# A change to a kernel

A Trainium2 kernel in Tile for eight cores. Each change is traced through the code before it is run; then its result is given, and at the end why.

## The inputs

From the reference program:

~~~python
kernel_name = 'mk_vit_tower_postln_d1_tok_img256_r4_887709'
~~~

The reference program's inputs, by name, type and shape, before any split over the cores:

~~~text
x: bfloat16 [4, 64, 128, 64]
L0_tok_W: bfloat16 [64, 1152]
L0_attn_Wq: bfloat16 [64, 64]
L0_attn_bq: bfloat16 [64]
L0_attn_Wk: bfloat16 [64, 64]
L0_attn_bk: bfloat16 [64]
L0_attn_Wv: bfloat16 [64, 64]
L0_attn_bv: bfloat16 [64]
L0_ffn_Wq_pk: bfloat16 [64, 512]
L0_ffn_pk_keys: bfloat16 [2, 64, 8, 32]
L0_ffn_Wq: bfloat16 [64, 512]
L0_ffn_keys_table: bfloat16 [32768, 64]
L0_ffn_values_table: bfloat16 [32768, 64]
L0_ffn_Wo: bfloat16 [512, 64]
~~~

## The kernel

This version passes the check below.

~~~python
import numpy as np
import ml_dtypes
import concourse.bass as bass
from concourse import mybir
DT = mybir.dt
A = mybir.AluOpType
AF = mybir.ActivationFunctionType
AX = mybir.AxisListType
F32, F16, BF = DT.float32, DT.float16, DT.bfloat16
NEG = -1e30
EPS_SEL = 2.0 ** -10
CUT = 40.0
ALL = ("core_a", "core_b", "hbm")
RG = [list(range(8))]
def input_shard_spec():
    return {
        "x": (("core_a", "core_b"), None, None, None),
        "L0_ffn_pk_keys": (None, None, ALL, None),
        "L0_ffn_Wq": (None, ALL),
        "L0_ffn_keys_table": (ALL, None),
        "L0_ffn_values_table": (ALL, None),
        "L0_ffn_Wo": (ALL, None),
    }
def _consts():
    k = np.arange(9)[:, None]
    p = np.arange(16)[None]
    ang = 2 * np.pi * k * p / 16
    dft = np.concatenate([np.cos(ang), -np.sin(ang)]) / 4.0
    dft[np.abs(dft) < 1e-12] = 0.0
    i = np.arange(128)
    ident = np.eye(128, dtype=np.float32)
    m_qk = np.where(i[None, :] <= i[:, None], 0.0, NEG)
    m_kq = np.where(i[:, None] <= i[None, :], 0.0, NEG)
    sq = np.concatenate([ident, m_qk, m_kq], axis=1).astype(ml_dtypes.bfloat16)
    off = np.stack([np.full(128, NEG), np.zeros(128)]).astype(np.float32)
    return dft.astype(np.float16), sq, off
def kernel(tc, ins, outs):
    nc = tc.nc
    V, S, G, PE = nc.vector, nc.scalar, nc.gpsimd, nc.tensor
    dft_np, sq_np, off_np = _consts()
    dft_d = nc.inline_tensor(dft_np, name="c_dft")
    sq_d = nc.inline_tensor(sq_np, name="c_sq")
    off_d = nc.inline_tensor(off_np, name="c_off")
    pid = nc.partition_id()
    half = pid % 2
    from contextlib import ExitStack
    with ExitStack() as st:
        cp = st.enter_context(tc.tile_pool(name="const", bufs=1))
        wp = st.enter_context(tc.tile_pool(name="work", bufs=2))
        psx = st.enter_context(tc.tile_pool(name="psx", bufs=2, space=bass.MemoryType.PSUM))
        psm = st.enter_context(tc.tile_pool(name="psm", bufs=2, space=bass.MemoryType.PSUM))
        psk = st.enter_context(tc.tile_pool(name="psk", bufs=1, space=bass.MemoryType.PSUM))
        pso = st.enter_context(tc.tile_pool(name="pso", bufs=1, space=bass.MemoryType.PSUM))
        def ptile(name):
            return psm.tile([128, 512], F32, name=name, tag="m")
        xf = cp.tile([128, 72, 64], BF, name="xf")
        wtok = cp.tile([18, 64, 2, 64], BF, name="wtok")
        dft = cp.tile([18, 16], F16, name="dft")
        x = ins["x"]
        nc.sync.dma_start(out=wtok[:, :, 0, :], in_=ins["L0_tok_W"].rearrange("d (q c) -> q d c", c=64))
        nc.scalar.dma_start(out=dft[:], in_=dft_d[:, :])
        nc.sync.dma_start(out=xf[0:64, :, :], in_=x[0, :, 0:72, :])
        nc.sync.dma_start(out=xf[64:128, 0:64, :], in_=x[0, :, 64:128, :])
        sq = cp.tile([128, 384], BF, name="sq")
        nc.scalar.dma_start(out=sq[:], in_=sq_d[:, :])
        ident, m_qk, m_kq = sq[:, 0:128], sq[:, 128:256], sq[:, 256:384]
        wqa = cp.tile([128, 64], BF, name="wqa")
        wka = cp.tile([128, 64], BF, name="wka")
        wva = cp.tile([128, 65], BF, name="wva")
        for t in (wqa, wka, wva):
            V.memset(t[:], 0.0)
        V.memset(wva[64:65, 64:65], 1.0)
        for t, w, b in ((wqa, "Wq", "bq"), (wka, "Wk", "bk"), (wva, "Wv", "bv")):
            nc.scalar.dma_start(out=t[0:64, 0:64], in_=ins["L0_attn_" + w][:, :])
        for t, w, b in ((wqa, "Wq", "bq"), (wka, "Wk", "bk"), (wva, "Wv", "bv")):
            nc.sync.dma_start(out=t[64:65, 0:64], in_=ins["L0_attn_" + b][:].unsqueeze(0))
        kin = cp.tile([128, 64], BF, name="kin")
        V.memset(kin[:], 0.0)
        for p in range(2):
            nc.sync.dma_start(out=kin[64 * p:64 * p + 64, 32 * p:32 * p + 32],
                              in_=ins["L0_ffn_pk_keys"][p, :, 0, :])
        offv = cp.tile([128, 1], F32, name="offv")
        nc.sync.dma_start(out=offv[:], in_=off_d[bass.ds(half, 1), :].rearrange("a p -> p a"))
        wx = cp.tile([64, 128], BF, name="wx")
        for p in range(2):
            nc.sync.dma_start(out=wx[:, p * 32:p * 32 + 32],
                              in_=ins["L0_ffn_Wq_pk"][:, bass.ds(pid * 32 + p * 256, 32)])
        nc.sync.dma_start(out=wx[:, 64:128], in_=ins["L0_ffn_Wq"][:, :])
        wo = cp.tile([128, 64], BF, name="wo")
        V.memset(wo[64:128, :], 0.0)
        nc.sync.dma_start(out=wo[0:64, :], in_=ins["L0_ffn_Wo"][:, :])
        tab = cp.tile([128, 32, 128], BF, name="tab")
        nc.sync.dma_start(out=tab[:, :, 0:64], in_=ins["L0_ffn_values_table"].rearrange("(c p) d -> p c d", p=128))
        nc.sync.dma_start(out=tab[:, :, 64:128], in_=ins["L0_ffn_keys_table"].rearrange("(c p) d -> p c d", p=128))
        wz = cp.tile([128, 512], BF, name="wz")
        V.memset(wz[:], 0.0)
        ones = cp.tile([128, 128], BF, name="ones")
        V.memset(ones[:], 1.0)
        act0 = cp.tile([128, 1], F32, name="act0")
        S.activation(act0[:], wz[:, 0:1], AF.Exp)
        ps_w = ptile("ps_w")
        for i in range(16):
            PE.matmul(ps_w[:], wz[:, 0:128], wz[:], start=True, stop=True)
        h0s = cp.tile([128, 1024], F16, name="h0s")
        V.memset(h0s[64:128, :], 0.0)
        V.memset(h0s[64:65, :], 1.0)
        q1 = cp.tile([128, 512], F16, name="q1")
        V.memset(q1[64:128, :], 0.0)
        k1 = cp.tile([128, 1024], F16, name="k1")
        V.memset(k1[64:128, :], 0.0)
        V.memset(k1[64:65, :], 1.0)
        neghalf = cp.tile([128, 4], F32, name="neghalf")
        G.memset(neghalf[:], -0.5)
        kaug = cp.tile([128, 64, 64], BF, name="kaug")
        kaf = kaug[:].rearrange("q a b -> q (a b)")
        G.memset(kaf[64:128, :], 0.0)
        G.memset(kaf[64:66, :], 1.0)
        qg = [cp.tile([128, 512], F16, name=f"qg{i}") for i in range(3)]
        for t in qg:
            G.memset(t[64:128, :], 0.0)
        vt = [cp.tile([128, 512], F16, name=f"vt{i}") for i in range(2)]
        for t in vt:
            G.memset(t[64:128, :], 0.0)
        qa = cp.tile([128, 4096], F16, name="qa")
        kx = cp.tile([128, 4096], F16, name="kx")
        vwa = cp.tile([128, 32, 65], F16, name="vwa")
        ps_m = psx.tile([128, 64, 16], F32, name="ps_m", tag="x")
        for g in range(4):
            gs = slice(g * 16, g * 16 + 16)
            V.tensor_copy(wtok[:, gs, 1, :], wtok[:, gs, 0, :])
            for d in range(g * 16, g * 16 + 16):
                PE.matmul(ps_m[:, d, :], wtok[:, d, :, :].rearrange("q u c -> q (u c)"), dft[:],
                          start=True, stop=True)
        m16 = cp.tile([128, 16, 64], F16, name="m16")
        psm_v = ps_m[:].rearrange("q d p -> q p d")
        S.copy(m16[:, 0:8, :], psm_v[:, 0:8, :])
        V.tensor_copy(m16[:, 8:16, :], psm_v[:, 8:16, :])
        V.tensor_copy(xf[64:128, 64:72, :], xf[64:128, 63:64, :].broadcast_to([64, 8, 64]))
        xv = xf[:].rearrange("q (n p) v -> q n p v", p=8)
        ps_l, ps_u = ptile("ps_l"), ptile("ps_u")
        for p in range(16):
            n0, pp = (0, p) if p < 8 else (1, p - 8)
            for u, ps in ((0, ps_l), (1, ps_u)):
                PE.matmul(ps[0:64, :], m16[64 * u:64 * u + 64, p, :],
                          xv[64 * u:64 * u + 64, n0:n0 + 8, pp, :].rearrange("q n v -> q v n"),
                          start=(p == 0), stop=(p == 15))
        h0v = h0s[0:64, :].rearrange("q (h v n) -> q h v n", h=2, n=16)
        for hf in range(2):
            vs = bass.ds(half * 32, 32) if hf == 0 else bass.ds(32 - half * 32, 32)
            for u, ps in ((0, ps_l), (1, ps_u)):
                src = ps[0:64, :].rearrange("q (v n) -> q v n", n=8)[:, vs, :]
                dst = h0v[:, hf, :, 8 * u:8 * u + 8]
                V.tensor_copy(dst, src)
        ps = ptile("ps_kt")
        PE.matmul(ps[0:64, 0:128], kin[:], ident, start=True, stop=True)
        kbd = cp.tile([128, 128], BF, name="kbd")
        G.memset(kbd[:], 0.0)
        S.copy(kbd[0:64, :], ps[0:64, 0:128])
        G.tensor_copy(kaug[0:32, :, :], kbd[0:32, 0:64].unsqueeze(1).broadcast_to([32, 64, 64]))
        G.tensor_copy(kaug[32:64, :, :], kbd[32:64, 64:128].unsqueeze(2).broadcast_to([32, 64, 64]))
        G.memset(qa[0:64, :], 0.0)
        G.memset(kx[0:64, :], 0.0)
        G.memset(kx[0:1, :], 1.0)
        G.memset(vwa[:, :, 64:65], 1.0)
        ps = ptile("ps_q")
        PE.matmul(ps[0:64, :], wqa[:], h0s[:, 0:512], start=True, stop=True)
        S.mul(q1[0:64, :], ps[0:64, :], 0.125)
        ps = psx.tile([128, 2, 512], F32, name="ps_k", tag="x")
        for i in range(2):
            PE.matmul(ps[0:64, i, :], wka[:], h0s[:, i * 512:i * 512 + 512], start=True, stop=True)
        V.tensor_copy(k1[0:64, 0:512], ps[0:64, 0, :])
        S.copy(k1[0:64, 512:1024], ps[0:64, 1, :])
        v1 = cp.tile([128, 8, 65], F16, name="v1")
        h0t = cp.tile([128, 4, 64], F32, name="h0t")
        def to_row(nmx, row):
            ps = ptile("ps_row")
            p0 = 64 if row is None else 0
            for i in range(4):
                PE.matmul(ps[p0:p0 + 1, i * 128:i * 128 + 128], nmx[:, i:i + 1], ident, start=True, stop=True)
            return ps[p0:p0 + 1, :]
        mx = cp.tile([128, 4, 2], F32, name="mx1")
        for i in range(4):
            w = (i + 1) * 128
            ps = psx.tile([128, 2, 512], F32, name="ps_s", tag="x")
            PE.matmul(ps[:, 0, w - 128:w], ident, m_qk, start=True, stop=True)
            PE.matmul(ps[:, 0, 0:w], q1[:, i * 128:i * 128 + 128], k1[:, 0:w], start=False, stop=True, skip_group_check=True)
            PE.matmul(ps[:, 1, :], q1[:, i * 128:i * 128 + 128], k1[:, 512:1024], start=True, stop=True)
            V.tensor_reduce(mx[:, i, 0:1], ps[:, 0, 0:w], axis=AX.X, op=A.max)
            V.tensor_reduce(mx[:, i, 1:2], ps[:, 1, :], axis=AX.X, op=A.max)
        for g in range(2):
            ps = ptile("ps_v")
            pv = ps[:, 0:260].rearrange("q (a b) -> q a b", b=65)
            for i in range(4):
                t = g * 4 + i
                PE.matmul(pv[:, i, :], h0s[:, t * 128:t * 128 + 128], wva[:], start=True, stop=True)
            S.copy(v1[:, g * 4:g * 4 + 4, :], pv)
        ps = ptile("ps_h0t")
        ph = ps[:, 0:256].rearrange("q (a b) -> q a b", b=64)
        for i in range(4):
            PE.matmul(ph[:, i, :], h0s[0:64, i * 128:i * 128 + 128], ident[0:64, 0:64], start=True, stop=True)
        S.copy(h0t[:], ph)
        mxo = cp.tile([128, 4], F32, name="mxo1")
        V.scalar_tensor_tensor(out=mxo[:], in0=mx[:, :, 1], scalar=offv[:, 0:1], in1=mx[:, :, 0], op0=A.add, op1=A.max)
        nmx = cp.tile([128, 4], BF, name="nmx1")
        V.tensor_scalar(nmx[:], mxo[:], -1.0, None, A.mult)
        row = to_row(nmx, None)
        S.copy(q1[64:65, :], row)
        po = pso.tile([128, 4, 65], F32, name="po1", tag="o")
        pts = []
        def pv1(kb):
            lo, pt = pts[kb]
            for i in range(lo // 128, 4):
                PE.matmul(po[:, i, :], pt[:, i * 128:i * 128 + 128], v1[:, kb, :],
                          start=(kb == 0 and i == 0), stop=True, skip_group_check=True)
        for kb in range(8):
            lo = kb * 128 if kb < 4 else 0
            ps = ptile("ps_st")
            if kb < 4:
                PE.matmul(ps[:, lo:lo + 128], ident, m_kq, start=True, stop=True)
            PE.matmul(ps[:, lo:512], k1[:, kb * 128:kb * 128 + 128], q1[:, lo:512], start=(kb >= 4), stop=True, skip_group_check=True)
            pt = wp.tile([128, 512], F16, name="pt", tag="pt", bufs=4)
            S.activation(pt[:, lo:512], ps[:, lo:512], AF.Exp, bias=(0.0 if kb < 4 else offv[:, 0:1]))
            pts.append((lo, pt))
            if kb:
                pv1(kb - 1)
        pv1(7)
        def layernorm(z, out_of):
            st6 = wp.tile([128, 4, 6], F32, name="st6", tag="st6", bufs=1)
            mv = wp.tile([128, 4, 2], F32, name="mv", tag="mv", bufs=1)
            rstd = wp.tile([128, 4], F32, name="rstd", tag="rstd", bufs=1)
            for i in range(4):
                V.bn_stats(st6[:, i, :], z[:, i, :])
            for i in range(4):
                V.bn_aggr(mv[:, i, :], st6[:, i, :])
            V.tensor_scalar(rstd[:], mv[:, :, 1], 1e-5, None, A.add)
            G.tensor_tensor(out=rstd[:], in0=rstd[:], in1=neghalf[:], op=A.pow)
            for i in range(4):
                V.tensor_scalar(out_of(i), z[:, i, :], mv[:, i, 0:1], rstd[:, i:i + 1], A.subtract, A.mult)
        rs = cp.tile([128, 4], F32, name="rs1")
        V.reciprocal(rs[:], po[:, :, 64])
        z1 = cp.tile([128, 4, 64], F32, name="z1")
        for i in range(4):
            V.scalar_tensor_tensor(out=z1[:, i, :], in0=po[:, i, 0:64], scalar=rs[:, i:i + 1], in1=h0t[:, i, :],
                                   op0=A.mult, op1=A.add)
        h16 = cp.tile([128, 4, 64], F16, name="h16")
        layernorm(z1[:], lambda i: h16[:, i, :])
        ht = cp.tile([64, 512], F16, name="ht")
        ps = ptile("ps_ht")
        for i in range(4):
            PE.matmul(ps[0:64, i * 128:i * 128 + 128], h16[:, i, :], ident, start=True, stop=True)
        V.tensor_copy(ht[:], ps[0:64, :])
        hall = cp.tile([64, 8, 512], F16, name="hall")
        with tc.collective(replica_groups=RG, shared_outs=[hall[:]], sems=1) as cc:
            (recv,) = cc.sems
            cc.remote_dma_broadcast_einops(hall[:], ht[:], remote_sem=recv, repeat="R p f -> S p R f")
            cc.wait_inc(recv, 16, acquire=[hall[:]])
        part = cp.tile([128, 8, 256], F16, name="part")
        V.tensor_scalar(wx[:, 64:128], wx[:, 64:128], 0.125, None, A.mult)
        rzs = {}
        def front(r):
            qr = qg[r % 3]
            ps = ptile("ps_qp")
            PE.matmul(ps[:], wx[:], hall[:, r, :], start=True, stop=True)
            yield
            S.copy(qr[0:64, :], ps[0:64, :])
            S.copy(qa[64:128, r * 512:r * 512 + 512], ps[64:128, :])
            yield
            ps = ptile("ps_s2")
            sv = ps[:].rearrange("q (a b) -> q a b", b=128)
            for i in range(4):
                PE.matmul(sv[:, i, :], qr[:, i * 128:i * 128 + 128], kbd[:], start=True, stop=True)
            yield
            t16 = wp.tile([128, 4, 2, 16], F32, name="t16", tag="t16")
            for i in range(4):
                for p in range(2):
                    src = sv[:, i, p * 64:p * 64 + 64]
                    s2 = wp.tile([128, 64], F32, name="s2", tag="s2", bufs=4)
                    V.max(t16[:, i, p, 0:8], src)
                    V.match_replace(s2[:], in_to_replace=t16[:, i, p, 0:8], in_values=src, imm_value=-3e38)
                    V.max(t16[:, i, p, 8:16], s2[:])
                yield
            cand = wp.tile([128, 4, 50], F32, name="cand", tag="cand")
            off = 0
            for r0 in range(8):
                L = 16 // (r0 + 1)
                V.tensor_tensor(out=cand[:, :, off:off + L], in0=t16[:, :, 1, 0:L],
                                in1=t16[:, :, 0, r0:r0 + 1].broadcast_to([128, 4, L]), op=A.add)
                off += L
            V.tensor_tensor(out=cand[:, :, off:off + 8], in0=t16[:, :, 0, 8:16],
                            in1=t16[:, :, 1, 0:1].broadcast_to([128, 4, 8]), op=A.add)
            yield
            f16_ = wp.tile([128, 4, 16], F32, name="f16_", tag="f16_")
            for i in range(4):
                c2 = wp.tile([128, 50], F32, name="c2", tag="c2", bufs=4)
                V.max(f16_[:, i, 0:8], cand[:, i, :])
                V.match_replace(c2[:], in_to_replace=f16_[:, i, 0:8], in_values=cand[:, i, :], imm_value=-3e38)
                V.max(f16_[:, i, 8:16], c2[:])
                if i % 2:
                    yield
            cc_ = wp.tile([128, 4], F32, name="cc_", tag="cc_")
            chl = wp.tile([128, 4, 2], F16, name="chl", tag="chl")
            V.scalar_tensor_tensor(out=cc_[:], in0=f16_[:, :, 0], scalar=EPS_SEL - CUT, in1=f16_[:, :, 15],
                                   op0=A.add, op1=A.max)
            V.tensor_scalar(cc_[:], cc_[:], -1.0, EPS_SEL, A.mult, A.add)
            V.tensor_copy(chl[:, :, 0], cc_[:])
            V.tensor_tensor(out=chl[:, :, 1], in0=cc_[:], in1=chl[:, :, 0], op=A.subtract)
            ps = ptile("ps_c")
            for i in range(4):
                PE.matmul(ps[64:66, i * 128:i * 128 + 128], chl[:, i, :], ident, start=True, stop=True)
            V.tensor_tensor(out=f16_[:], in0=f16_[:], in1=cc_[:].unsqueeze(2).broadcast_to([128, 4, 16]), op=A.add)
            yield
            S.copy(qr[64:66, :], ps[64:66, :])
            ez = wp.tile([128, 4, 16], BF, name="ez", tag="ez")
            S.activation(ez[:], f16_[:], AF.Exp)
            yield
            rz = wp.tile([128, 4], F32, name="rz", tag="rz")
            V.tensor_reduce(rz[:], ez[:], axis=AX.X, op=A.add)
            V.reciprocal(rz[:], rz[:])
            rzh = wp.tile([128, 2, 4], BF, name="rzh", tag="rzh")
            V.tensor_copy(rzh[:, 0, :], rz[:])
            V.tensor_tensor(out=rzh[:, 1, :], in0=rz[:], in1=rzh[:, 0, :], op=A.subtract)
            rzb = wp.tile([128, 2, 4, 128], BF, name="rzb", tag="rzb")
            G.tensor_copy(rzb[:], rzh[:].unsqueeze(3).broadcast_to([128, 2, 4, 128]))
            rzs[r] = rzb
            yield
        def finish_kv(r, kv):
            rzb = rzs.pop(r)
            psz = ptile("ps_z")
            for i in range(4):
                for h in range(2):
                    PE.matmul(psz[:, i * 128:i * 128 + 128], rzb[:, h, i, :], ident, start=(h == 0), stop=(h == 1))
            zb = wp.tile([128, 512], F32, name="zb", tag="zb")
            S.copy(zb[:], psz[:])
            V.tensor_tensor(out=kx[64:128, r * 512:r * 512 + 512], in0=kv[64:128, :], in1=zb[64:128, :], op=A.mult)
            V.tensor_tensor(out=vt[r % 2][0:64, :], in0=kv[0:64, :], in1=zb[0:64, :], op=A.mult)
        def attn(r):
            b, qh = r // 2, r % 2
            k0 = b * 1024
            ps = ptile("ps_vw")
            pw = ps[:, 0:256].rearrange("q (a b) -> q a b", b=64)
            for i in range(4):
                PE.matmul(pw[:, i, :], vt[r % 2][:, i * 128:i * 128 + 128], wo[:], start=True, stop=True)
            yield
            S.copy(vwa[:, r * 4:r * 4 + 4, 0:64], pw)
            mx = wp.tile([128, 4, 2], F32, name="mx", tag="mx")
            for i in range(4):
                q = qa[:, r * 512 + i * 128:r * 512 + i * 128 + 128]
                w = (i + 1) * 128
                ps = ptile("ps_s")
                PE.matmul(ps[:, w - 128:w], ident, m_qk, start=True, stop=True)
                PE.matmul(ps[:, 0:w], q, kx[:, r * 512:r * 512 + w], start=False, stop=True, skip_group_check=True)
                V.tensor_reduce(mx[:, i, 0:1], ps[:, 0:w], axis=AX.X, op=A.max)
                if qh:
                    ps = ptile("ps_s")
                    PE.matmul(ps[:], q, kx[:, k0:k0 + 512], start=True, stop=True)
                    V.tensor_reduce(mx[:, i, 1:2], ps[:], axis=AX.X, op=A.max)
                yield
            nmx = wp.tile([128, 4], F16, name="nmx", tag="nmx")
            if qh:
                V.tensor_tensor(out=mx[:, :, 0], in0=mx[:, :, 0], in1=mx[:, :, 1], op=A.max)
            V.tensor_scalar(nmx[:], mx[:, :, 0], -1.0, None, A.mult)
            yield
            row = to_row(nmx, 0)
            yield
            S.copy(qa[0:1, r * 512:r * 512 + 512], row)
            po = pso.tile([128, 4, 65], F32, name="po", tag="o")
            nkb = 4 * qh + 4
            pend = []
            def pv():
                kb, lo, pt = pend.pop(0)
                for i in range(lo // 128, 4):
                    PE.matmul(po[:, i, :], pt[:, i * 128:i * 128 + 128], vwa[:, b * 8 + kb, :],
                              start=(kb == 0 and i == 0), stop=True, skip_group_check=True)
            for kb in range(nkb):
                d = kb - 4 * qh
                lo = max(d, 0) * 128
                ps = ptile("ps_st")
                if d >= 0:
                    PE.matmul(ps[:, lo:lo + 128], ident, m_kq, start=True, stop=True)
                PE.matmul(ps[:, lo:512], kx[:, k0 + kb * 128:k0 + kb * 128 + 128], qa[:, r * 512 + lo:r * 512 + 512],
                          start=(d < 0), stop=True, skip_group_check=True)
                pt = wp.tile([128, 512], F16, name="pt", tag="pt", bufs=4)
                S.activation(pt[:, lo:512], ps[:, lo:512], AF.Exp)
                pend.append((kb, lo, pt))
                if len(pend) > 1:
                    pv()
                yield
            pv()
            yield
            rs = wp.tile([128, 4], F32, name="rs", tag="rs")
            V.reciprocal(rs[:], po[:, :, 64])
            V.tensor_tensor(out=part[:, r, :].rearrange("q (a b) -> q a b", b=64), in0=po[:, :, 0:64],
                            in1=rs[:].unsqueeze(2).broadcast_to([128, 4, 64]), op=A.mult)
            yield
        def advance(queue):
            while queue:
                try:
                    next(queue[0])
                    return
                except StopIteration:
                    queue.pop(0)
        for _ in front(0):
            pass
        fronts, attns, ret = [], [], []
        kvs, left, emitted = {}, {r: 16 for r in range(8)}, set()
        def retrieve(u, w):
            r, jj = u
            if r not in kvs:
                kvs[r] = psk.tile([128, 512], F32, name="kv", tag="kv")
            for s in range(2):
                PE.matmul(kvs[r][:], tab[:, 2 * jj + s, :], w[:, s * 512:s * 512 + 512],
                          start=(left[r] == 16 and s == 0), stop=(left[r] == 1 and s == 1))
            left[r] -= 1
            if left[r] == 0:
                finish_kv(r, kvs.pop(r))
                attns.append(attn(r))
        prev = None
        for t in range(128 + 6):
            if t < 128:
                r, jj = divmod(t, 16)
                if jj == 0 and r + 1 < 8:
                    fronts.append(front(r + 1))
                xs = psx.tile([128, 2, 512], F32, name="xs", tag="x")
                for s in range(2):
                    j = 2 * jj + s
                    PE.matmul(xs[:, s, :], kaf[:, j * 128:j * 128 + 128], qg[r % 3][:], start=True, stop=True)
                e = wp.tile([128, 1024], BF, name="e", tag="e", bufs=8)
                S.activation(e[:], xs[:].rearrange("q a b -> q (a b)"), AF.Exp)
            for item in [i for i in ret if i[0] <= t]:
                ret.remove(item)
                retrieve(*item[1:])
            if prev is not None:
                pu, pe = prev
                b = wp.tile([128, 1024], BF, name="b", tag="b", bufs=8)
                V.tensor_scalar(b[:], pe[:], 1.0, None, A.is_ge)
                w = wp.tile([128, 1024], BF, name="w", tag="w", bufs=8)
                pool = pu[1] % 2 == 0
                (G if pool else V).tensor_tensor(out=w[:], in0=b[:], in1=pe[:], op=A.mult)
                ret.append((t + (3 if pool else 1), pu, w))
            prev = ((r, jj), e) if t < 128 else None
            advance(fronts)
            advance(attns)
        while attns:
            advance(attns)
        prc = cp.tile([128, 8, 256], F16, name="prc")
        with tc.collective(replica_groups=RG, shared_outs=[prc[:]], sems=1) as cc:
            (recv,) = cc.sems
            cc.remote_dma_broadcast_einops(prc[:], part[:], remote_sem=recv, rearrange="R p S f -> S p R f")
            cc.wait_inc(recv, 16, acquire=[prc[:]])
        ps = ptile("ps_y")
        for r in range(8):
            PE.matmul(ps[:, 0:256], ident, prc[:, r, :], start=(r == 0), stop=False)
        PE.matmul(ps[:, 0:256], ident, h16[:].rearrange("q a b -> q (a b)"), start=False, stop=True)
        y = cp.tile([128, 4, 64], BF, name="y")
        layernorm(ps[:, 0:256].rearrange("q (a b) -> q a b", b=64), lambda i: y[:, i, :])
        yall = cp.tile([128, 8, 256], BF, name="yall")
        with tc.collective(replica_groups=RG, shared_outs=[yall[:]], sems=1) as cc:
            (recv,) = cc.sems
            cc.remote_dma_broadcast_einops(yall[:], y[:].rearrange("q a b -> q (a b)"), remote_sem=recv,
                                           repeat="R p f -> S p R f")
            cc.wait_inc(recv, 16, acquire=[yall[:]])
        o = outs[0][:, :, :].flatten().rearrange("(t p d) -> p t d", p=128, d=64)
        yv = yall[:].rearrange("p r (i d) -> p (r i) d", d=64)
        nc.sync.dma_start(out=o, in_=yv)
~~~

## The check

Each version is built for the chip and then run in the instruction-level simulator with its race detector on. The run must end, and the outputs must be finite and agree with the reference within bounds. A version can fail by a data race, a semaphore race, a deadlock, NaN or inf, wrong values, a read of memory that it has not written, or a refusal by the build. The simulator fills memory that was never written with NaN and refuses most reads of bytes that still belong to an earlier tile. Tile gives a tile its slot at its first write; tiles of one tag take their slots in the order in which the code first writes them, while other ready work may be reordered; a deadlock over slots is found when the kernel is built.

## Change 1, to the kernel above

~~~diff
--- before.py
+++ after.py
@@ -161,6 +161,7 @@
         G.memset(qa[0:64, :], 0.0)
         G.memset(kx[0:64, :], 0.0)
         G.memset(kx[0:1, :], 1.0)
+        G.memset(kx[32:33, :], 1.0)
         G.memset(vwa[:, :, 64:65], 1.0)
         ps = ptile("ps_q")
         PE.matmul(ps[0:64, :], wqa[:], h0s[:, 0:512], start=True, stop=True)
@@ -224,17 +225,16 @@
             if kb:
                 pv1(kb - 1)
         pv1(7)
-        def layernorm(z, out_of):
-            st6 = wp.tile([128, 4, 6], F32, name="st6", tag="st6", bufs=1)
-            mv = wp.tile([128, 4, 2], F32, name="mv", tag="mv", bufs=1)
-            rstd = wp.tile([128, 4], F32, name="rstd", tag="rstd", bufs=1)
-            for i in range(4):
+        def layernorm(z, out_of, n):
+            st6 = wp.tile([128, 4, 6], F32, name="st6", tag="st6")
+            mv = wp.tile([128, 4, 2], F32, name="mv", tag="mv")
+            rstd = wp.tile([128, 4], F32, name="rstd", tag="rstd")
+            for i in range(n):
                 V.bn_stats(st6[:, i, :], z[:, i, :])
-            for i in range(4):
+            for i in range(n):
                 V.bn_aggr(mv[:, i, :], st6[:, i, :])
-            V.tensor_scalar(rstd[:], mv[:, :, 1], 1e-5, None, A.add)
-            G.tensor_tensor(out=rstd[:], in0=rstd[:], in1=neghalf[:], op=A.pow)
-            for i in range(4):
+            G.tensor_scalar(rstd[:, 0:n], mv[:, 0:n, 1], 1e-5, -0.5, A.add, A.pow)
+            for i in range(n):
                 V.tensor_scalar(out_of(i), z[:, i, :], mv[:, i, 0:1], rstd[:, i:i + 1], A.subtract, A.mult)
         rs = cp.tile([128, 4], F32, name="rs1")
         V.reciprocal(rs[:], po[:, :, 64])
@@ -243,7 +243,7 @@
             V.scalar_tensor_tensor(out=z1[:, i, :], in0=po[:, i, 0:64], scalar=rs[:, i:i + 1], in1=h0t[:, i, :],
                                    op0=A.mult, op1=A.add)
         h16 = cp.tile([128, 4, 64], F16, name="h16")
-        layernorm(z1[:], lambda i: h16[:, i, :])
+        layernorm(z1[:], lambda i: h16[:, i, :], 4)
         ht = cp.tile([64, 512], F16, name="ht")
         ps = ptile("ps_ht")
         for i in range(4):
@@ -254,27 +254,33 @@
             (recv,) = cc.sems
             cc.remote_dma_broadcast_einops(hall[:], ht[:], remote_sem=recv, repeat="R p f -> S p R f")
             cc.wait_inc(recv, 16, acquire=[hall[:]])
-        part = cp.tile([128, 8, 256], F16, name="part")
-        V.tensor_scalar(wx[:, 64:128], wx[:, 64:128], 0.125, None, A.mult)
-        rzs = {}
-        def front(r):
+        wx_s = cp.tile([64, 128], BF, name="wx_s")
+        V.tensor_copy(wx_s[:, 0:64], wx[:, 0:64])
+        V.tensor_scalar(wx_s[:, 64:128], wx[:, 64:128], 0.125, None, A.mult)
+        hres = cp.tile([64, 4, 128], F16, name="hres")
+        V.tensor_copy(hres[:], hall[:].rearrange("q (g a) t -> q g (a t)", a=2)[:, :, bass.ds(pid * 128, 128)])
+        part = cp.tile([128, 4, 512], F16, name="part")
+        zbs, rzbs = {}, {}
+        def front(r, i0=0, n=4):
             qr = qg[r % 3]
-            ps = ptile("ps_qp")
-            PE.matmul(ps[:], wx[:], hall[:, r, :], start=True, stop=True)
-            yield
-            S.copy(qr[0:64, :], ps[0:64, :])
-            S.copy(qa[64:128, r * 512:r * 512 + 512], ps[64:128, :])
-            yield
+            if i0 == 0:
+                ps = ptile("ps_qp")
+                PE.matmul(ps[:], wx_s[:], hall[:, r, :], start=True, stop=True)
+                S.copy(qr[0:64, :], ps[0:64, :])
+                S.copy(qa[64:128, r * 512:r * 512 + 512], ps[64:128, :])
+                rzbs[r] = wp.tile([128, 2, 4, 128], BF, name="rzb", tag="rzb")
+                yield
             ps = ptile("ps_s2")
             sv = ps[:].rearrange("q (a b) -> q a b", b=128)
-            for i in range(4):
-                PE.matmul(sv[:, i, :], qr[:, i * 128:i * 128 + 128], kbd[:], start=True, stop=True)
+            for i in range(n):
+                c0 = (i0 + i) * 128
+                PE.matmul(sv[:, i, :], qr[:, c0:c0 + 128], kbd[:], start=True, stop=True)
             yield
             t16 = wp.tile([128, 4, 2, 16], F32, name="t16", tag="t16")
-            for i in range(4):
+            for i in range(n):
                 for p in range(2):
                     src = sv[:, i, p * 64:p * 64 + 64]
-                    s2 = wp.tile([128, 64], F32, name="s2", tag="s2", bufs=4)
+                    s2 = wp.tile([128, 64], F32, name="s2", tag="s2", bufs=8)
                     V.max(t16[:, i, p, 0:8], src)
                     V.match_replace(s2[:], in_to_replace=t16[:, i, p, 0:8], in_values=src, imm_value=-3e38)
                     V.max(t16[:, i, p, 8:16], s2[:])
@@ -283,14 +289,14 @@
             off = 0
             for r0 in range(8):
                 L = 16 // (r0 + 1)
-                V.tensor_tensor(out=cand[:, :, off:off + L], in0=t16[:, :, 1, 0:L],
-                                in1=t16[:, :, 0, r0:r0 + 1].broadcast_to([128, 4, L]), op=A.add)
+                V.tensor_tensor(out=cand[:, 0:n, off:off + L], in0=t16[:, 0:n, 1, 0:L],
+                                in1=t16[:, 0:n, 0, r0:r0 + 1].broadcast_to([128, n, L]), op=A.add)
                 off += L
-            V.tensor_tensor(out=cand[:, :, off:off + 8], in0=t16[:, :, 0, 8:16],
-                            in1=t16[:, :, 1, 0:1].broadcast_to([128, 4, 8]), op=A.add)
+            V.tensor_tensor(out=cand[:, 0:n, off:off + 8], in0=t16[:, 0:n, 0, 8:16],
+                            in1=t16[:, 0:n, 1, 0:1].broadcast_to([128, n, 8]), op=A.add)
             yield
             f16_ = wp.tile([128, 4, 16], F32, name="f16_", tag="f16_")
-            for i in range(4):
+            for i in range(n):
                 c2 = wp.tile([128, 50], F32, name="c2", tag="c2", bufs=4)
                 V.max(f16_[:, i, 0:8], cand[:, i, :])
                 V.match_replace(c2[:], in_to_replace=f16_[:, i, 0:8], in_values=cand[:, i, :], imm_value=-3e38)
@@ -299,86 +305,93 @@
                     yield
             cc_ = wp.tile([128, 4], F32, name="cc_", tag="cc_")
             chl = wp.tile([128, 4, 2], F16, name="chl", tag="chl")
-            V.scalar_tensor_tensor(out=cc_[:], in0=f16_[:, :, 0], scalar=EPS_SEL - CUT, in1=f16_[:, :, 15],
+            V.scalar_tensor_tensor(out=cc_[:, 0:n], in0=f16_[:, 0:n, 0], scalar=EPS_SEL - CUT, in1=f16_[:, 0:n, 15],
                                    op0=A.add, op1=A.max)
-            V.tensor_scalar(cc_[:], cc_[:], -1.0, EPS_SEL, A.mult, A.add)
-            V.tensor_copy(chl[:, :, 0], cc_[:])
-            V.tensor_tensor(out=chl[:, :, 1], in0=cc_[:], in1=chl[:, :, 0], op=A.subtract)
+            V.tensor_scalar(cc_[:, 0:n], cc_[:, 0:n], -1.0, EPS_SEL, A.mult, A.add)
+            V.tensor_copy(chl[:, 0:n, 0], cc_[:, 0:n])
+            V.tensor_tensor(out=chl[:, 0:n, 1], in0=cc_[:, 0:n], in1=chl[:, 0:n, 0], op=A.subtract)
             ps = ptile("ps_c")
-            for i in range(4):
+            for i in range(n):
                 PE.matmul(ps[64:66, i * 128:i * 128 + 128], chl[:, i, :], ident, start=True, stop=True)
-            V.tensor_tensor(out=f16_[:], in0=f16_[:], in1=cc_[:].unsqueeze(2).broadcast_to([128, 4, 16]), op=A.add)
-            yield
-            S.copy(qr[64:66, :], ps[64:66, :])
+            V.tensor_tensor(out=f16_[:, 0:n], in0=f16_[:, 0:n], in1=cc_[:, 0:n].unsqueeze(2).broadcast_to([128, n, 16]), op=A.add)
+            S.copy(qr[64:66, i0 * 128:(i0 + n) * 128], ps[64:66, 0:n * 128])
+            yield
             ez = wp.tile([128, 4, 16], BF, name="ez", tag="ez")
-            S.activation(ez[:], f16_[:], AF.Exp)
-            yield
+            S.activation(ez[:, 0:n], f16_[:, 0:n], AF.Exp)
             rz = wp.tile([128, 4], F32, name="rz", tag="rz")
-            V.tensor_reduce(rz[:], ez[:], axis=AX.X, op=A.add)
-            V.reciprocal(rz[:], rz[:])
+            V.tensor_reduce(rz[:, 0:n], ez[:, 0:n], axis=AX.X, op=A.add)
+            V.reciprocal(rz[:, 0:n], rz[:, 0:n])
             rzh = wp.tile([128, 2, 4], BF, name="rzh", tag="rzh")
-            V.tensor_copy(rzh[:, 0, :], rz[:])
-            V.tensor_tensor(out=rzh[:, 1, :], in0=rz[:], in1=rzh[:, 0, :], op=A.subtract)
-            rzb = wp.tile([128, 2, 4, 128], BF, name="rzb", tag="rzb")
-            G.tensor_copy(rzb[:], rzh[:].unsqueeze(3).broadcast_to([128, 2, 4, 128]))
-            rzs[r] = rzb
+            V.tensor_copy(rzh[:, 0, 0:n], rz[:, 0:n])
+            V.tensor_tensor(out=rzh[:, 1, 0:n], in0=rz[:, 0:n], in1=rzh[:, 0, 0:n], op=A.subtract)
+            yield
+            rzb = rzbs[r]
+            G.tensor_copy(rzb[:, :, i0:i0 + n, :], rzh[:, :, 0:n].unsqueeze(3).broadcast_to([128, 2, n, 128]))
+            if i0 + n == 4:
+                yield
+                psz = ptile("ps_z")
+                for i in range(4):
+                    for h in range(2):
+                        PE.matmul(psz[:, i * 128:i * 128 + 128], rzb[:, h, i, :], ident, start=(h == 0), stop=(h == 1))
+                zb = wp.tile([128, 512], F32, name="zb", tag="zb")
+                S.copy(zb[:], psz[:])
+                zbs[r] = zb
             yield
         def finish_kv(r, kv):
-            rzb = rzs.pop(r)
-            psz = ptile("ps_z")
-            for i in range(4):
-                for h in range(2):
-                    PE.matmul(psz[:, i * 128:i * 128 + 128], rzb[:, h, i, :], ident, start=(h == 0), stop=(h == 1))
-            zb = wp.tile([128, 512], F32, name="zb", tag="zb")
-            S.copy(zb[:], psz[:])
+            zb = zbs.pop(r)
             V.tensor_tensor(out=kx[64:128, r * 512:r * 512 + 512], in0=kv[64:128, :], in1=zb[64:128, :], op=A.mult)
             V.tensor_tensor(out=vt[r % 2][0:64, :], in0=kv[0:64, :], in1=zb[0:64, :], op=A.mult)
-        def attn(r):
-            b, qh = r // 2, r % 2
-            k0 = b * 1024
+        def values(r):
             ps = ptile("ps_vw")
             pw = ps[:, 0:256].rearrange("q (a b) -> q a b", b=64)
             for i in range(4):
                 PE.matmul(pw[:, i, :], vt[r % 2][:, i * 128:i * 128 + 128], wo[:], start=True, stop=True)
-            yield
             S.copy(vwa[:, r * 4:r * 4 + 4, 0:64], pw)
-            mx = wp.tile([128, 4, 2], F32, name="mx", tag="mx")
+            yield
+        oas = {}
+        def attn(r, kr):
+            diag = kr == r
+            k0, q0 = kr * 512, r * 512
+            mx = wp.tile([128, 4], F32, name="mx", tag="mx")
             for i in range(4):
-                q = qa[:, r * 512 + i * 128:r * 512 + i * 128 + 128]
-                w = (i + 1) * 128
+                q = qa[:, q0 + i * 128:q0 + i * 128 + 128]
+                w = (i + 1) * 128 if diag else 512
                 ps = ptile("ps_s")
-                PE.matmul(ps[:, w - 128:w], ident, m_qk, start=True, stop=True)
-                PE.matmul(ps[:, 0:w], q, kx[:, r * 512:r * 512 + w], start=False, stop=True, skip_group_check=True)
-                V.tensor_reduce(mx[:, i, 0:1], ps[:, 0:w], axis=AX.X, op=A.max)
-                if qh:
-                    ps = ptile("ps_s")
-                    PE.matmul(ps[:], q, kx[:, k0:k0 + 512], start=True, stop=True)
-                    V.tensor_reduce(mx[:, i, 1:2], ps[:], axis=AX.X, op=A.max)
+                if diag:
+                    PE.matmul(ps[:, w - 128:w], ident, m_qk, start=True, stop=True)
+                PE.matmul(ps[:, 0:w], q, kx[:, k0:k0 + w], start=not diag, stop=True, skip_group_check=True)
+                V.tensor_reduce(mx[:, i:i + 1], ps[:, 0:w], axis=AX.X, op=A.max)
                 yield
             nmx = wp.tile([128, 4], F16, name="nmx", tag="nmx")
-            if qh:
-                V.tensor_tensor(out=mx[:, :, 0], in0=mx[:, :, 0], in1=mx[:, :, 1], op=A.max)
-            V.tensor_scalar(nmx[:], mx[:, :, 0], -1.0, None, A.mult)
-            yield
-            row = to_row(nmx, 0)
-            yield
-            S.copy(qa[0:1, r * 512:r * 512 + 512], row)
+            V.tensor_scalar(nmx[:], mx[:], -1.0, None, A.mult)
+            p0 = 32 if diag else 0
+            ps = ptile("ps_row")
+            for i in range(4):
+                PE.matmul(ps[p0:p0 + 1, i * 128:i * 128 + 128], nmx[:, i:i + 1], ident, start=True, stop=True)
+            S.copy(qa[p0:p0 + 1, q0:q0 + 512], ps[p0:p0 + 1, :])
+            yield
+            merge = diag and r in oas
+            if merge:
+                fab = wp.tile([128, 2, 4], F32, name="fab", tag="fab")
+                V.tensor_scalar(fab[:, 0, :], nmx[:], 0.0, None, A.min)
+                V.tensor_scalar(fab[:, 1, :], nmx[:], 0.0, -1.0, A.max, A.mult)
+                S.activation(fab[:], fab[:], AF.Exp)
+                oa = oas.pop(r)
+                V.tensor_tensor(out=oa[:], in0=oa[:], in1=fab[:, 0, :].unsqueeze(2).broadcast_to([128, 4, 65]), op=A.mult)
             po = pso.tile([128, 4, 65], F32, name="po", tag="o")
-            nkb = 4 * qh + 4
             pend = []
             def pv():
                 kb, lo, pt = pend.pop(0)
                 for i in range(lo // 128, 4):
-                    PE.matmul(po[:, i, :], pt[:, i * 128:i * 128 + 128], vwa[:, b * 8 + kb, :],
+                    PE.matmul(po[:, i, :], pt[:, i * 128:i * 128 + 128], vwa[:, kr * 4 + kb, :],
                               start=(kb == 0 and i == 0), stop=True, skip_group_check=True)
-            for kb in range(nkb):
-                d = kb - 4 * qh
-                lo = max(d, 0) * 128
+            for kb in range(4):
+                lo = kb * 128 if diag else 0
                 ps = ptile("ps_st")
-                if d >= 0:
+                if diag:
                     PE.matmul(ps[:, lo:lo + 128], ident, m_kq, start=True, stop=True)
-                PE.matmul(ps[:, lo:512], kx[:, k0 + kb * 128:k0 + kb * 128 + 128], qa[:, r * 512 + lo:r * 512 + 512],
-                          start=(d < 0), stop=True, skip_group_check=True)
+                PE.matmul(ps[:, lo:512], kx[:, k0 + kb * 128:k0 + kb * 128 + 128], qa[:, q0 + lo:q0 + 512],
+                          start=not diag, stop=True, skip_group_check=True)
                 pt = wp.tile([128, 512], F16, name="pt", tag="pt", bufs=4)
                 S.activation(pt[:, lo:512], ps[:, lo:512], AF.Exp)
                 pend.append((kb, lo, pt))
@@ -386,12 +399,44 @@
                     pv()
                 yield
             pv()
-            yield
+            if not diag:
+                oa = cp.tile([128, 4, 65], F32, name=f"oa{r}")
+                V.tensor_copy(oa[:], po[:])
+                oas[r] = oa
+                yield
+                return
+            src = po
+            if merge:
+                src = wp.tile([128, 4, 65], F32, name="om", tag="om")
+                V.tensor_tensor(out=src[:], in0=po[:], in1=fab[:, 1, :].unsqueeze(2).broadcast_to([128, 4, 65]), op=A.mult)
+                V.tensor_tensor(out=src[:], in0=src[:], in1=oa[:], op=A.add)
             rs = wp.tile([128, 4], F32, name="rs", tag="rs")
-            V.reciprocal(rs[:], po[:, :, 64])
-            V.tensor_tensor(out=part[:, r, :].rearrange("q (a b) -> q a b", b=64), in0=po[:, :, 0:64],
-                            in1=rs[:].unsqueeze(2).broadcast_to([128, 4, 64]), op=A.mult)
-            yield
+            V.reciprocal(rs[:], src[:, :, 64])
+            V.tensor_tensor(out=part[:, r // 2, (r % 2) * 256:(r % 2) * 256 + 256].rearrange("q (a b) -> q a b", b=64),
+                            in0=src[:, :, 0:64], in1=rs[:].unsqueeze(2).broadcast_to([128, 4, 64]), op=A.mult)
+            yield
+            if r % 2:
+                exchange(r // 2)
+                yield
+        def exchange(g):
+            prc = wp.tile([128, 8, 64], F16, name="prc", tag="prc")
+            with tc.collective(replica_groups=RG, shared_outs=[prc[:]], sems=1) as cc:
+                (recv,) = cc.sems
+                cc.remote_dma_broadcast_einops(prc[:], part[:, g, :].rearrange("p (s f) -> p s f", f=64),
+                                               remote_sem=recv, rearrange="R p S f -> S p R f")
+                cc.wait_inc(recv, 16, acquire=[prc[:]])
+            ps = ptile("ps_y")
+            PE.matmul(ps[:, 0:64], hres[:, g, :], ident[0:64, 0:64], start=True, stop=False)
+            for h in range(8):
+                PE.matmul(ps[:, 0:64], ident, prc[:, h, :], start=False, stop=(h == 7))
+            y = wp.tile([128, 64], BF, name="y", tag="y")
+            layernorm(ps[:, 0:64].unsqueeze(1), lambda i: y[:], 1)
+            yall = wp.tile([128, 8, 64], BF, name="yall", tag="yall")
+            with tc.collective(replica_groups=RG, shared_outs=[yall[:]], sems=1) as cc:
+                (recv,) = cc.sems
+                cc.remote_dma_broadcast_einops(yall[:], y[:], remote_sem=recv, repeat="R p f -> S p R f")
+                cc.wait_inc(recv, 16, acquire=[yall[:]])
+            nc.sync.dma_start(out=outs[0][g, :, :].rearrange("(t p) d -> p t d", p=128), in_=yall[:])
         def advance(queue):
             while queue:
                 try:
@@ -399,66 +444,57 @@
                     return
                 except StopIteration:
                     queue.pop(0)
-        for _ in front(0):
+        units = [(0, h * 256, 256, list(range(4 * k, 4 * k + 4))) for h in range(2) for k in range(8)]
+        units += [(r, 0, 512, [2 * k, 2 * k + 1]) for r in range(1, 8) for k in range(16)]
+        for _ in front(0, 0, 2):
             pass
-        fronts, attns, ret = [], [], []
-        kvs, left, emitted = {}, {r: 16 for r in range(8)}, set()
-        def retrieve(u, w):
-            r, jj = u
+        fronts, attns, ret = [front(0, 2, 2)], [], []
+        kvs, left = {}, {r: 16 for r in range(8)}
+        def retrieve(unit, w):
+            r, lo, n, chunks = unit
             if r not in kvs:
                 kvs[r] = psk.tile([128, 512], F32, name="kv", tag="kv")
-            for s in range(2):
-                PE.matmul(kvs[r][:], tab[:, 2 * jj + s, :], w[:, s * 512:s * 512 + 512],
-                          start=(left[r] == 16 and s == 0), stop=(left[r] == 1 and s == 1))
+            for k, j in enumerate(chunks):
+                first, last = left[r] == 16 and k == 0, k == len(chunks) - 1 and left[r] == 1
+                PE.matmul(kvs[r][:, lo:lo + n], tab[:, j, :], w[:, k * n:k * n + n], start=first, stop=last,
+                          skip_group_check=True)
             left[r] -= 1
             if left[r] == 0:
                 finish_kv(r, kvs.pop(r))
-                attns.append(attn(r))
+                attns.append(values(r))
+                if r < 7 and r % 2 == 0:
+                    attns.append(attn(r + 1, r))
+                attns.append(attn(r, r))
         prev = None
         for t in range(128 + 6):
             if t < 128:
-                r, jj = divmod(t, 16)
-                if jj == 0 and r + 1 < 8:
+                r, lo, n, chunks = units[t]
+                if t % 16 == 0 and r + 1 < 8:
                     fronts.append(front(r + 1))
-                xs = psx.tile([128, 2, 512], F32, name="xs", tag="x")
-                for s in range(2):
-                    j = 2 * jj + s
-                    PE.matmul(xs[:, s, :], kaf[:, j * 128:j * 128 + 128], qg[r % 3][:], start=True, stop=True)
+                xs = psx.tile([128, 1024], F32, name="xs", tag="x")
+                for k, j in enumerate(chunks):
+                    PE.matmul(xs[:, k * n:k * n + n], kaf[:, j * 128:j * 128 + 128], qg[r % 3][:, lo:lo + n],
+                              start=True, stop=True)
                 e = wp.tile([128, 1024], BF, name="e", tag="e", bufs=8)
-                S.activation(e[:], xs[:].rearrange("q a b -> q (a b)"), AF.Exp)
+                S.activation(e[:], xs[:], AF.Exp)
             for item in [i for i in ret if i[0] <= t]:
                 ret.remove(item)
                 retrieve(*item[1:])
             if prev is not None:
-                pu, pe = prev
+                pu, pe, pj = prev
                 b = wp.tile([128, 1024], BF, name="b", tag="b", bufs=8)
                 V.tensor_scalar(b[:], pe[:], 1.0, None, A.is_ge)
                 w = wp.tile([128, 1024], BF, name="w", tag="w", bufs=8)
-                pool = pu[1] % 2 == 0
+                pool = pj % 2 == 0
                 (G if pool else V).tensor_tensor(out=w[:], in0=b[:], in1=pe[:], op=A.mult)
                 ret.append((t + (3 if pool else 1), pu, w))
-            prev = ((r, jj), e) if t < 128 else None
+            prev = (units[t], e, t % 16) if t < 128 else None
             advance(fronts)
+            if t == 3:
+                for _ in fronts[0]:
+                    pass
             advance(attns)
+            if t % 4 == 0:
+                advance(attns)
         while attns:
             advance(attns)
-        prc = cp.tile([128, 8, 256], F16, name="prc")
-        with tc.collective(replica_groups=RG, shared_outs=[prc[:]], sems=1) as cc:
-            (recv,) = cc.sems
-            cc.remote_dma_broadcast_einops(prc[:], part[:], remote_sem=recv, rearrange="R p S f -> S p R f")
-            cc.wait_inc(recv, 16, acquire=[prc[:]])
-        ps = ptile("ps_y")
-        for r in range(8):
-            PE.matmul(ps[:, 0:256], ident, prc[:, r, :], start=(r == 0), stop=False)
-        PE.matmul(ps[:, 0:256], ident, h16[:].rearrange("q a b -> q (a b)"), start=False, stop=True)
-        y = cp.tile([128, 4, 64], BF, name="y")
-        layernorm(ps[:, 0:256].rearrange("q (a b) -> q a b", b=64), lambda i: y[:, i, :])
-        yall = cp.tile([128, 8, 256], BF, name="yall")
-        with tc.collective(replica_groups=RG, shared_outs=[yall[:]], sems=1) as cc:
-            (recv,) = cc.sems
-            cc.remote_dma_broadcast_einops(yall[:], y[:].rearrange("q a b -> q (a b)"), remote_sem=recv,
-                                           repeat="R p f -> S p R f")
-            cc.wait_inc(recv, 16, acquire=[yall[:]])
-        o = outs[0][:, :, :].flatten().rearrange("(t p d) -> p t d", p=128, d=64)
-        yv = yall[:].rearrange("p r (i d) -> p (r i) d", d=64)
-        nc.sync.dma_start(out=o, in_=yv)
~~~

### Trace

**Step 1. The hunks.**
- `kx[32:33, :]` is set to 1.
- `layernorm` takes `n`, its three tags go to two slots, and the power moves to `G.tensor_scalar`.
- `wx_s` and `hres` are new const tiles, and `part` becomes [128,4,512].
- `front` takes `i0, n`; `rzb` is made early, and `ps_z`/`zb` move into `front`.
- `finish_kv` reads `zbs`. `values` is split from `attn(r, kr)`, which gains `oa{r}`, `fab` and `om`.
- `exchange(g)` replaces the single tail exchange, with `prc`, `y` and `yall` rotating in `wp`.
- `units` splits r=0 into two column halves; the main loop and the attention rate change.

**Step 2. Split of r=0: are the query columns ready?** Units t=0..7 read `qg[0][:, 0:256]`, and t=8..15 read columns 256:512. `front(0,0,2)` is drained before the loop. It copies rows 0:64 for all 512 columns and rows 64:66 for 0:256. `front(0,2,2)` receives advances at t=0..3 and is drained by `if t == 3`, which writes rows 64:66 of 256:512 before t=8. At t=3 `fronts[0]` is still that generator, because it has nine yields. With n=2, every read of `t16`, `cand`, `cc_`, `rz` and `rzh` is cut to `0:n`, so no unwritten column is read.

**Step 3. PSUM `kv` with two column halves.** Unit 1 takes the vector path and retires at t=3; unit 0 takes Pool and retires at t=4. So unit 1 sees `left == 16`, and its k=0 matmul has `start=True` on columns 0:256. The Trainium skill's PSUM page says such a matmul clears the written bits over the whole 2 KiB bank in the quadrants written. All 128 output partitions are covered, so the first no-start write to 256:512 overwrites and later ones add. Columns 0:256 are not cleared again, since `first` is true only once. Each `xs` piece is 256 columns at k*256, so none crosses a bank. Pieces sharing a bank each use start, but none is accumulated later. Every one of the 32 chunks appears once per half.

**Step 4. Later fronts and `zb`.** `front(1)` has 13 yields and runs from t=4 to t=16. Its `qr[64:66]` copy comes with the tenth advance, t=13, before t=16 reads it. `front(2)` starts at t=17 and reaches the copy at t=26, before t=32. `zb` for r=0 exists at t=3 and is popped at t=18, when the Pool unit 14 retires (15+3). `zb` for r=1 is made at t=16 and r=2's at t=29, after r=0's was consumed, so two slots suffice. The third `rzb` is written long after r=0's last read by `ps_z`.

**Step 5. Could `vt[r % 2]` be overwritten before `values(r)` is emitted?** An even r queues 1+10+10 = 21 steps, an odd r 1+11 = 12. There are 20 advances in sixteen trips. From t=18 to t=33 twenty of the 21 steps go; `values(1)` is queued at t=34 and emitted at about t=35. `finish_kv(3)` rewrites `vt[1]` at t=66. The queue drains before t=50, when `values(2)` joins it. The pace holds for the later pairs, so `vt` is safe.

**Step 6. Two shift rows.** `attn(1,0)` first sees rows 0 and 32 of `qa` as zero, so it finds a, writes row 0 = -a and forms exp(s-a). `attn(1,1)` then measures b-a through row 0, writes row 32 = a-b, and forms exp(s-b). With d = a-b in `nmx`, `fab[:,0]` is exp(min(d,0)) for `oa` and `fab[:,1]` is exp(-max(d,0)) for `po`. Both end at the common maximum, the denominator in column 64 included. The fp16 rounding cancels, because the same rounded `nmx` enters the scores and `fab`. For even r, row 0 stays zero and row 32 alone carries the shift. `kx` rows 0 and 32 are both 1 and the other low rows 0.

Output at partition 32 with M=1 is a permitted column-tile start. Queries for r+1 are in `qa` already at t=4 for r=1, well before t=18.

**Step 7. Order of PSUM tiles.** psx takes four banks, psm two, psk one, pso one: eight, as before. `ps_s2` stays live across yields while attention uses tag "m"; its readers need only `t16` and `s2`, with eight `s2` slots, and no later "m" tile. `ps_y` waits for the exchange, whose input `part` was computed from earlier tiles. No cycle appears. `po` tiles are made one at a time, since only `queue[0]` advances.

**Step 8. Exchange layout.** `part[:, r//2, (r%2)*256 + i*64]` gives eight 64-column token tiles, s = (r%2)*4+i. Core s receives them as `prc` [128,8,64], matching "S p R f". `hres` takes columns pid*128 of the joined 1024 tokens, the same tile. `yall[:, R]` is therefore tile R, and "(t p) d -> p t d" places it correctly. Each group occurs after its odd r has written its half, and g=3 runs in the final drain.

**Step 9. Reuse of `prc` and `yall` by remote writes.** Four exchanges share two slots, so a peer could in principle write a slot still being read. Each is declared through `shared_outs`, and consumers are held by `cc.wait_inc(recv, 16, acquire=...)`. Collectives send ready signals that peers wait for, and all cores run one program. How semaphores are recycled over nine collectives is not printed; no visible line shows a conflicting increment.

**Step 10. Operands and space.** `G.tensor_scalar` reads `mv` in SBUF, so Pool touches no PSUM. Pool already performs `A.pow`; the two-scalar form is new, and the Trainium skill does not say whether it is refused. `ps_y` is read by the vector engine only. `neghalf` is merely unused. Const tiles come to about 100 KB and work tiles about 75 KB per partition, far under 208 KiB. `wx_s` is fully written before `ps_qp`.

**Step 11. Weighing.** No fault is established. The riskiest access is the repeated remote write into rotating `prc`/`yall`, closed by `shared_outs` with `acquire`; next is the half-bank accumulation, closed by the single `start`. The forecast is a pass, with some doubt over collective reuse and the Pool power form.

Verdict before the run: it passes the check (chance of passing: 77 in 100).

### Result

The version was refused by the build.

~~~text
AssertionError: tensor_scalar on nc.gpsimd: op0=add and op1=pow must each be one of bypass, add, subtract, mult, max, min, is_equal, is_gt, is_ge, is_le, is_lt, the Pool engine's TENSOR_SCALAR op set (neuron-cc: NCC_IXCG966 "Instruction engine check failed (Pool)"; a bit-vector op pair is a Vector-engine-only form there, NCC_IBIR766). not_equal and the bit-vector ops run on nc.vector.tensor_scalar; divide, pow, mod and abs_max on neither engine's tensor_scalar
~~~

## Trying a fix

The message refuses a `tensor_scalar` on `nc.gpsimd` with `op0=add` and `op1=pow`. Its list of Pool operations holds `add` but not `pow`, and it says that `pow` runs on neither engine's `tensor_scalar`. The change brought this about by fusing two instructions into `G.tensor_scalar(rstd[:, 0:n], mv[:, 0:n, 1], 1e-5, -0.5, A.add, A.pow)`. Moving that line to `V` would be refused too. The version before the change added 1e-5 with `V.tensor_scalar` and raised to -0.5 with `G.tensor_tensor`, whose second input was `neghalf`; it passed. A repair can supply that pair at width `n`, which is 4 for the first call and 1 in `exchange`. `neghalf` is still allocated with four columns and filled. No other `tensor_scalar` in the version uses `A.pow` or runs on `G`.

~~~diff
--- before.py
+++ after.py
@@ -234,5 +234,6 @@
             for i in range(n):
                 V.bn_aggr(mv[:, i, :], st6[:, i, :])
-            G.tensor_scalar(rstd[:, 0:n], mv[:, 0:n, 1], 1e-5, -0.5, A.add, A.pow)
+            V.tensor_scalar(rstd[:, 0:n], mv[:, 0:n, 1], 1e-5, None, A.add)
+            G.tensor_tensor(out=rstd[:, 0:n], in0=rstd[:, 0:n], in1=neghalf[:, 0:n], op=A.pow)
             for i in range(n):
                 V.tensor_scalar(out_of(i), z[:, i, :], mv[:, i, 0:1], rstd[:, i:i + 1], A.subtract, A.mult)
~~~

Both instructions are forms that the passing version used, now cut to the `n` columns that `bn_aggr` wrote, so the refused pair is gone and no unwritten column is read. No tile is added and every operand lies in SBUF. The remaining risk is a fault that the refusal hid: the `pid * 128` slice of `hall`, the half-bank accumulation in `kv`, or the four exchanges over two slots. A pass is more likely than not. Chance of passing: 70 in 100.

The patched version passed the check.

The pass confirms that the Pool power form was what the build refused, and that no fault behind it fails the check; the patched version was not run on a chip. The patch cures the fault for the check. It gives up only the fusion: the add returns to `V`, and `rstd` passes from there to Pool. The message's list admits `add`, so the add could likely have stayed on `G.tensor_scalar`, which no run tested.

## Why change 1 failed

The rule comes from the build's assertion, which is raised as the instruction is built: an op is judged for the instruction form and the engine together. `layernorm(z1[:], lambda i: h16[:, i, :], 4)` is the first caller, ahead of the first collective. Before the change, these lines were protected because the power was a two-tensor operation that read its exponent from `neghalf`.

On a chip. The build refuses this version, so no program exists and nothing reaches a chip.

The trace in hindsight. Step 10 went wrong. It noted that "Pool already performs `A.pow`; the two-scalar form is new", left the doubt open and passed on. Step 11 counted it among the doubts and still forecast a pass. The use of `pow` in `tensor_tensor` says nothing of `tensor_scalar`, whose op set is another. The removed lines were the clue: the earlier code did the add on `V` and kept a tile only to hold the exponent. Such a detour suggests that the scalar form is not available. Step 10 dismissed the tile as "merely unused".

The counts of steps 4 and 9 hold. In step 4, `front(1)` has 13 yields, one of them behind `if i0 + n == 4`; its last yield falls at t=16, where `zb` is made, and the `qr` copy falls at t=13. In step 9, the collectives are one for `hall` and two for each of four groups, nine, as stated. Step 9 rested the reuse of `prc` and `yall` on `shared_outs` and the ready signals, without a printed line for peer readiness; the patched version keeps the same exchange and passes.

To carry over. When a change folds two instructions into one, or moves an op to another instruction form, check that op for that form on that engine; its use in `tensor_tensor` on Pool does not make it legal in `tensor_scalar`. A constant tile left without readers by the change is a sign to ask why it was there.
